# A change to a kernel

A Trainium2 kernel in raw Bass. Each change is traced through the code before it is run; then its result is given, and at the end why.

## The inputs

From the reference program:

~~~python
kernel_name = 'mk_flamingo_gated_d1_seqx_r8_79acd5'
~~~

The reference program's inputs, by name, type and shape:

~~~text
x: float32 [2, 512, 128]
ctx_1024: float32 [2, 154, 128]
g_xattn: float32 [1]
g_ffn: float32 [1]
L0_xattn_Wq: float32 [128, 128]
L0_xattn_Wk: float32 [128, 128]
L0_xattn_Wv: float32 [128, 128]
L0_xattn_Wo: float32 [128, 128]
L0_ffn_Wr: float32 [128, 8]
L0_ffn_W1: float32 [8, 128, 512]
L0_ffn_b1: float32 [8, 512]
L0_ffn_W2: float32 [8, 512, 128]
L0_ffn_b2: float32 [8, 128]
~~~

## The kernel

This version passes the check below. Parts that the changes do not touch are left out, as marked.

~~~python
from contextlib import ExitStack
import concourse.bass as bass
from concourse import mybir
F32 = mybir.dt.float32
F32R = mybir.dt.float32r
BF16 = mybir.dt.bfloat16
F16 = mybir.dt.float16
U32 = mybir.dt.uint32
ALU = mybir.AluOpType
ACT = mybir.ActivationFunctionType
AX = mybir.AxisListType
P = 128
B, S, D = 2, 512, 128
C = 154
H, HD = 16, 8
T = B * S
NT = T // P
# ... lines 18 to 21 left out
E, F = 8, 512
FC = F // P
TOPK = 2
CAP = max(1, int(T * 1.25 / E))
SLOTS = TOPK * CAP
ST = -(-SLOTS // P)
STORED = E - 2
PLACES = (E * SLOTS // P + 1) * P
LAST = SLOTS - (ST - 1) * P
ROW = 132
SCALE = float(HD) ** -0.5
# ... lines 33 to 36 left out
NG = 4 * B
VW = 32
ONES_AT = (2 * HD, HD + 1)
SPLIT_FIRST = 4
# ... lines 41 to 46 stand in the diff
    return [(0, 3, C), (3, 3, C), (6, 3, C), (9, 3, C), (12, 2, C), (14, 2, C)]
def build(nc, x, ctxT, gx, gf, wqT, wkT, wvT, woT, wr, w1, b1T, w2, b2T, out):
    with ExitStack() as stack:
        def sb(name, shape, dt=F32):
            return stack.enter_context(nc.sbuf_tensor(name, shape, dt))
# ... lines 52 to 55 left out
        slots = nc.dram_tensor("slots", (PLACES, ROW), F32, kind="Internal").ap()
        results = nc.dram_tensor("results", (TOPK * T, D), F32, kind="Internal").ap()
        last_results = nc.dram_tensor("last_results", (T, D), F32, kind="Internal").ap()
# ... lines 59 to 70 left out
        slot0 = sb("slot0", [P, ROW])
        identf = sb("identf", [P, P])
# ... lines 73 to 79 left out
        mask_q = sb("mask_q", [P, 4, P], BF16)
        mask_k1 = sb("mask_k1", [P, 32], BF16)
        upto = sb("upto", [P, P], BF16)
# ... lines 83 to 89 stand in the diff
        rstd = sb("rstd", [P, NT])
        shift = sb("shift", [P, NT])
        xn_all = sb("xn_all", [P, 2 * NT * D])
# ... lines 93 to 113 left out
        p0 = p0_all[:, :].rearrange("p (t j q) -> p t j q", t=2, j=4)
        p1 = sb("p1", [P, 2, Q1])
        parts_all = sb("parts_all", [P, E * ST * ROW], F32R)
# ... lines 117 to 126 left out
        rows = sb("rows", [P, NT, ROW])
# ... lines 128 to 140 left out
        table_row = sb("table_row", [P, E, ST])
        share = sb("share", [P, 3, E, ST])
        slot_weight = sb("slot_weight", [P, E, ST])
# ... lines 144 to 148 left out
        xs = parts_all[:, :].bitcast(F32).rearrange("p (e n r) -> p e n r", e=E, n=ST)
        slot_f = sb("slot_f", [P, NT * TOPK])
        place_no = sb("place_no", [P, PICKED, SLOTS])
        half_rows = ON_CHIP * QT * SLOTS
        sel_first = parts_all[:, 0:half_rows].rearrange("p (e t s) -> p e t s", e=ON_CHIP, t=QT)
        sel_last = shared[:, 0:2 * 2 * FC * SLOTS].rearrange("p (e x) -> p e x", e=ON_CHIP)[
            :, :, 0:QT * SLOTS].rearrange("p e (t s) -> p e t s", t=QT)
        rows_part = top[:, :, :, :].rearrange("p t h d -> p (t h d)").rearrange("p (w t d) -> p w t d", w=2, t=NT)
        third_first = sb("third_first", [P, QT, SLOTS], F32R)
        sel_third = [third_first, *(a.rearrange("p (t s) -> p t s", t=2) for a in (
            shared[:, 2 * 2 * FC * SLOTS:(2 * 2 * FC + 2) * SLOTS], q_all[:, 2 * 2 * SLOTS:(2 * 2 + 2) * SLOTS]))]
# ... lines 160 to 163 left out
        xsT = q_all[:, 0:2 * 2 * SLOTS].rearrange("p (t w s) -> p t w s", t=2, w=2)
        hT = late[:, 0:2 * FC * SLOTS].rearrange("p (t c s) -> p t c s", t=2, c=FC)
        hT_part = shared[:, 0:2 * 2 * FC * SLOTS].rearrange("p (t w c s) -> p t w c s", t=2, w=2, c=FC)
# ... lines 167 to 174 left out
        fin = X
        def pick(e, n):
            return w1_all[:, 2 * F * n:2 * F * n + T] if e == STORED else w2_low[:, n].rearrange("p w c d -> p (w c d)")
# ... lines 178 to 183 stand in the diff
            return W1[:, e % 2] if e < SPLIT_FIRST else w_late[:, e - SPLIT_FIRST, 0]
        def w2_whole(e):
            return W2[:, e % 2] if e < SPLIT_FIRST else w_late[:, e - SPLIT_FIRST, 1].rearrange(
                "p (c d) -> p c d", c=FC)
        def w2_part(e):
# ... lines 189 to 195 stand in the diff
        av = psum("av", [P, 512])
        turn = [psum(f"turn{n}", [P, 512]) for n in range(2)]
# ... lines 198 to 203 left out
        consts1, consts2, consts3 = sem("consts1"), sem("consts2"), sem("consts3")
# ... lines 205 to 237 left out
        yT_ps, yT_ready, y_ps, y_ready = sem("yT_ps"), sem("yT_ready"), sem("y_ps"), sem("y_ready")
        back = [sem(f"back{n}") for n in range(2)]
        last_back, last_laid = sem("last_back"), sem("last_laid")
        last_in = [sem(f"last_in{h}") for h in range(2)]
        token_ready, pick_ready, y_split = sem("token_ready"), sem("pick_ready"), sem("y_split")
        sum_ps, sum_copied, sum_turned = sem("sum_ps"), sem("sum_copied"), sem("sum_turned")
        padded, weights_ready, index_ready = sem("padded"), sem("weights_ready"), sem("index_ready")
# ... lines 245 to 260 left out
        def maxima_beside(g, n):
            todo = maxima_todo[sum(shares[:g + 1]):sum(shares[:g + 2])]
# ... lines 263 to 277 left out
        FOLDED, TURNED = (sc[:, 3, :], sc1[:, :]), (sc[:, 0, :], av[:, :])
# ... lines 279 to 284 left out
        def fold_use(pair):
            return sum(t[0] not in ("pack", "turned") for t in turns[:turns.index(("fold", pair)) + 1])
        block = stack.enter_context(nc.Block())
        @block.sync
        def _(sp):
            sp.dma_start(X[:, 0:QT, :], x_d[:, 0:QT, :]).then_inc(x_in[0], 16)
            sp.dma_start(CT[:, :, 0:C], ctxT[:, :, 0:C]).then_inc(ctx_in, 16)
            sp.dma_start(CT[:, :, C:CP], ctxT[:, :, 0:CP - C]).then_inc(ctx_in, 16)
            sp.dma_start(X[:, QT:NT, :], x_d[:, QT:NT, :]).then_inc(x_in[1], 16)
            sp.dma_start(WV[:, :], wvT).then_inc(wv_in, 16)
            sp.wait_ge(zero_ready, 1)
            sp.dma_start(slots.rearrange("(p n) r -> p n r", p=P),
                         slot0[:, :].unsqueeze(1).to_broadcast([P, PLACES // P, ROW])).then_inc(laid, 16)
            def clear_table(g):
                sp.dma_start(res_d[:, g], zeros[:, :].unsqueeze(1).to_broadcast([P, NT, D])).then_inc(laid, 16)
            for g in range(TOPK):
                clear_table(g)
            sp.dma_start(G[:, 0:1], gx.partition_broadcast(P)).then_inc(small_in, 16)
            sp.dma_start(G[:, 1:2], gf.partition_broadcast(P)).then_inc(small_in, 16)
            sp.dma_start(WR[:, :], wr).then_inc(small_in, 16)
            sp.dma_start(B1[:, :, :], b1T).then_inc(small_in, 16)
            sp.dma_start(WO[:, :], woT).then_inc(wo_in, 16)
            sp.dma_start(B2[:, :], b2T).then_inc(wo_in, 16)
            for e in range(E):
                if e == 2:
                    sp.dma_start(last_d, zeros[:, :].unsqueeze(1).to_broadcast([P, NT, D])).then_inc(last_laid, 16)
                if 2 <= e < SPLIT_FIRST:
                    sp.wait_ge(w_split, e - 1)
                if e == SPLIT_FIRST:
                    sp.wait_ge(pv_done, NG - 1)
                if e == SPLIT_FIRST + 2:
                    sp.wait_ge(pv_done, NG)
                sp.dma_start(w1_whole(e), w1[e]).then_inc(w_in[e], 16)
                sp.dma_start(w2_whole(e), w2[e].rearrange("(c p) d -> p c d", p=P)).then_inc(w_in[e], 16)
            sp.wait_ge(sent, 16 * NT * TOPK)
# ... lines 320 to 329 stand in the diff
            sp.wait_ge(h_split, 2 * E)
            sp.wait_ge(last_back, 16 * ST)
            sp.dma_start(last_rows[:, 0:QT], last_d[:, 0:QT]).then_inc(last_in[0], 16)
            n = NT // NPIECES
            for c in range(0, NPIECES, 2):
                sp.wait_ge(fin_ready, c + 1)
                sp.dma_start(out_d[:, n * c:n * c + n, :], fin[:, n * c:n * c + n, :]).then_inc(stored, 16)
            sp.wait_ge(stored, 16 * NPIECES)
        @block.gpsimd
        def _(pool):
            steps = [0]
            def step(ins):
                steps[0] += 1
                ins.then_inc(pool_step, 1)
                pool.wait_ge(pool_step, steps[0])
# ... lines 345 to 348 left out
            pool.memset(identf[:, :], 0.0)
            step(pool.memset(head_mask[:, :, :], 1.0))
            step(pool.affine_select(out=identf[:, :], in_=identf[:, :], compare_op=ALU.not_equal, fill=1.0,
# ... lines 352 to 361 left out
            def packing(dst, part_of):
                for pair, part in enumerate(part_of):
                    m = dst[:, part, :, :, pair, :]
                    last = pool.affine_select(out=m, in_=m, compare_op=ALU.not_equal, fill=1.0, base=0,
                                              pattern=[[-HD, 4], [-32, 4], [-1, HD]], channel_multiplier=1)
                return last
            def root(tiles, n):
                pool.wait_ge(var_ready, n)
                nc.gpsimd.tensor_tensor(rstd[:, slice(*tiles)], mean_var[:, slice(*tiles), 1],
                                        half[:, slice(*tiles)], ALU.pow).then_inc(rstd_ready, 1)
# ... lines 372 to 374 left out
            pool.tensor_copy(identr[:, :], identf[:, :])
            pool.tensor_copy(identb[:, :], identf[:, :]).then_inc(consts2, 1)
# ... lines 377 to 382 left out
            for b in range(B):
                pool.tensor_copy(CT[:, b, CP:P + 4 * 32].rearrange("p (j k) -> p j k", k=32),
                                 CT[:, b, P:CP].unsqueeze(1).to_broadcast([P, 3, 32])).then_inc(ctx_rep, 1)
            def keys_for_max(b, h0):
                pool.tensor_tensor(kTr[:, b, h0:H],
                                   kT_part[:, 0, b, 0:C].unsqueeze(1).to_broadcast([P, H - h0, C]),
                                   head_mask[:, :, :].rearrange("p i j -> p (i j)")[:, h0:H].unsqueeze(2)
                                   .to_broadcast([P, H - h0, C]), ALU.mult).then_inc(kTr_ready, 1)
# ... lines 391 to 411 left out
            for b in range(B):
                pool.tensor_tensor(k1[:, b], k_pack[:, :, b, P:CP].unsqueeze(2).to_broadcast([P, 4, 4, 32]),
                                   block_mask[:, :].unsqueeze(1).unsqueeze(3).to_broadcast([P, 4, 4, 32]),
# ... lines 415 to 421 left out
                      allow_small_or_imprecise_dtypes=True)
            pool.iota(base[:, :, :], pattern=[[CAP, TOPK], [SLOTS, E]], base=-1, channel_multiplier=0,
                      allow_small_or_imprecise_dtypes=True)
# ... lines 425 to 437 stand in the diff
                e = n // 2
                pool.wait_ge(w_in[e], 32)
                w, part = ((w1_whole(e), w1_part[:, e]), (w2_whole(e), w2_part(e)))[n % 2]
                step(pool.tensor_copy(part[:, 0], w))
                last = pool.tensor_tensor(part[:, 1], w, part[:, 0], ALU.subtract)
                if n % 2:
                    last.then_inc(w_split, 1)
            def later_keys(g):
                pool.wait_ge(sc_free, 3 * g + 2)
                m = p0[:, g % 2, :, 0:P]
                pool.affine_select(out=m, in_=m, compare_op=ALU.is_ge, fill=0.0, base=0,
                                   pattern=[[0, 4], [1, P]], channel_multiplier=-1).then_inc(masked, 1)
            def send(k, t, choices=range(TOPK)):
# ... lines 451 to 453 left out
                for c in (TOPK * t + n for n in choices):
                    nc.gpsimd.indirect_dma_start(
                        out=slots, out_offset=bass.IndirectOffsetOnAxis(ap=slot_of[:, c:c + 1], axis=0),
                        in_=rows[:, t, :], in_offset=None,
                        bounds_check=E * SLOTS - 1, oob_is_err=False).then_inc(sent, 16)
            for g in range(NG - 1):
                if g == FIRST_PLACED:
                    root(blocks[0], 3)
                later_keys(g)
                if g < SPLIT_FIRST:
# ... lines 464 to 469 stand in the diff
            pool.wait_ge(laid, 16 * (1 + TOPK))
            pool.wait_ge(consts3, 2)
# ... lines 472 to 478 left out
            for e in range(STORED):
                pool.wait_ge(index_ready, 1 if e <= ON_CHIP else 2)
                pool.wait_ge(y_ready, e + 1)
# ... lines 482 to 489 stand in the diff
                        bounds_check=places - 1, oob_is_err=False).then_inc(landed, 16)
        @block.scalar
        def _(act):
            act.dma_start(WK[:, :], wkT).then_inc(wk_in, 16)
            act.dma_start(WQ[:, :], wqT).then_inc(wq_in, 16)
            def clear(dst, n):
                return act.activation(dst, zeros[:, :].unsqueeze(1).to_broadcast([P, n, D]), ACT.Copy)
# ... lines 497 to 500 left out
            act.activation(kT[:, :, :], sc1[:, 0:B * CP], ACT.Copy).then_inc(kT_ready, 1)
# ... lines 502 to 504 left out
            def high_queries(b):
                act.wait_ge(q_ps, b + 1)
                act.activation(qT[:, 0, b, :], (sc[:, 2, :], sc1[:, :])[b], ACT.Copy).then_inc(q_high, 1)
# ... lines 508 to 510 left out
            for i in range(4):
                act.wait_ge(k_packed_ps, i + 1)
                act.activation(k_pack[:, i], (sc1, av)[i % 2][:, 0:B * CP].rearrange("p (b k) -> p b k", b=B),
                               ACT.Identity, bias=minus_one[:, :]).then_inc(k_packed, 1)
            def place_values():
                act.wait_ge(kv_ps, 2)
                act.wait_ge(zeroed, 1)
                act.activation(v0[:, :, :, 0:HD],
                               av[:, 0:B * D].rearrange("p (b h d) -> p b h d", b=B, h=H),
                               ACT.Copy).then_inc(v_ready, 1)
                for j in range(4):
                    q = slice(32 * j, 32 * j + C1)
                    last_keys = av[q, B * D:2 * B * D].rearrange("p (b j i d) -> p b j i d", b=B, j=4, i=4)
# ... lines 524 to 539 left out
            def copy_values(pair):
                act.wait_ge(pv_done, 2 * pair + 2)
                if pair >= 2:
                    act.wait_ge(turn_full, fold_use(pair - 2))
                pieces = 1 if pair < NG // 2 - 1 else 2
                for n in range(pieces):
                    q = slice(S // pieces * n, S // pieces * (n + 1))
                    act.activation(oT[:, pair % 2, q], av[:, q], ACT.Copy).then_inc(oT_ready, 1)
            def exp_of_difference(k):
                tiles = slice(*blocks[k])
                act.wait_ge(diff_ready, k + 1)
                act.wait_ge(consts3, 2)
                act.activation(rows[:, tiles, D + 1], diff[:, tiles], ACT.Exp).then_inc(ediff_ready, 1)
            for g in range(NG):
# ... lines 554 to 556 left out
                for pair in range(2):
                    heads = slice(2 * pair, 2 * pair + 2)
                    act.wait_ge(sc_full, 3 * g + pair + 1)
                    act.activation(p0[:, t, heads, :], sc[:, heads, :], ACT.Exp,
                                   scale=SCALE).then_inc(sc_free, 1)
                act.wait_ge(sc_full, 3 * g + 3)
                act.activation(p1[:, t, :], sc1[:, 0:Q1], ACT.Exp, scale=SCALE).then_inc(sc_free, 1)
# ... lines 564 to 572 left out
            def copy_attention(h):
                q = slice(2 * P * h, 2 * P * (h + 1))
                act.wait_ge(attnT_ps, h + 1)
                act.activation(attnT[:, q], TURNED[h][:, q], ACT.Copy).then_inc(attnT_ready, 1)
            def normalised(tiles):
                act.wait_ge(shift_ready, 1)
                for t in range(*tiles):
                    act.activation(rows[:, t, 0:D], last_x1(t), ACT.Identity, bias=shift[:, t:t + 1],
                                   scale=rstd[:, t:t + 1]).then_inc(rows_ready, 1)
            def high_of_rows(t0, t1):
                tiles = slice(t0, t1)
                act.wait_ge(rows_ready, 1 + max(0, t1 - QT))
                act.activation(rows_part[:, 0, tiles, :], rows[:, tiles, 0:D], ACT.Copy).then_inc(rows_high, 1)
            def keep_residual(h):
                act.wait_ge(x1_ps, h + 1)
                act.activation(x1[:, slice(*HALVES[h]), :], sc[:, 1 + h, 0:2 * (D + E)].rearrange(
# ... lines 589 to 596 left out
            for pair in HALVES:
                normalised(pair)
                high_of_rows(*pair)
            def high_rows(e):
                act.wait_ge(xsT_ps, e + 1)
                if e >= 2:
                    act.wait_ge(h_ps, FC * (e - 1))
                act.activation(xsT[:, e % 2, 0, :], gathered(e), ACT.Copy).then_inc(xsT_high, 1)
# ... lines 605 to 612 stand in the diff
            def hidden(e):
                if e >= 2:
                    act.wait_ge(h_split, 2 * e - 2)
                for c in range(FC):
                    act.wait_ge(h_ps, FC * e + c + 1)
                    act.activation(hT[:, e % 2, c, :], sc[:, c, 0:SLOTS], ACT.Gelu,
                                   bias=B1[:, e, c:c + 1]).then_inc(h_ready, 1)
                    if e >= ON_CHIP and c == 1:
                        act.wait_ge(h_ready, FC * e + 2)
                        act.wait_ge(yT_ps, e - 1)
                        act.activation(hT_part[:, e % 2, 0, 0:2, 0:SLOTS], hT[:, e % 2, 0:2, :],
# ... lines 624 to 634 left out
            for e in range(ON_CHIP, E):
                if e + 1 < E:
                    high_rows(e + 1)
                hidden(e)
# ... lines 639 to 645 stand in the diff
            add_bias(E - 1)
            act.wait_ge(h_split, 2 * E)
            act.wait_ge(last_back, 16 * ST)
# ... lines 649 to 657 left out
        def _(pe):
            uses, full = [0], [0]
            occupied = [None, None]
            def bank(reader=None):
# ... lines 662 to 665 left out
                if reader is None:
# ... lines 667 to 675 left out
            for n in (4, 4, 2):
                pe.matmul(sc[:, 3, 0:n * P].rearrange("p (n d) -> p n d", n=n), zeros[:, :],
                          zeros[:, :].unsqueeze(1).to_broadcast([P, n, P]), start=True, stop=True,
# ... lines 679 to 681 left out
            pe.matmul(sc1[:, 0:B * CP], WK[:, :], CT[:, :, 0:CP], start=True, stop=True).then_inc(kv_ps, 1)
            def queries(b):
# ... lines 684 to 686 left out
                pe.matmul((sc[:, 2, :], sc1[:, :])[b], WQ[:, :], xnT[:, b, :], start=True,
                          stop=True).then_inc(q_ps, 1)
            def turn_rows(b):
                pe.wait_ge(xn_ready, b + 1)
                for t in range(QT):
                    mm = pe.transpose(sc[:, b, t * P:t * P + P], xn[:, QT * b + t, :], identf[:, :])
# ... lines 693 to 702 left out
            def pack_keys(i):
                if i >= 2:
                    pe.wait_ge(k_packed, i - 1)
                for part in range(2):
                    mm = pe.matmul((sc1, av)[i % 2][:, 0:B * CP],
# ... lines 708 to 738 left out
            def scores(g):
# ... lines 740 to 743 left out
                for j in range(4):
                    q = slice(32 * j, 32 * j + 32)
# ... lines 746 to 749 left out
            def last_scores(g):
# ... lines 751 to 753 left out
                pe.matmul(sc1[:, 0:Q1], k1[:, b, i].rearrange("p j k -> p (j k)"), q_pack[:, i, b, P:S],
# ... lines 755 to 757 left out
            def values(g):
# ... lines 759 to 763 left out
                for j in range(4):
                    at = VW * (4 * j + i) - HD * (i % 2)
# ... lines 766 to 768 left out
            def last_values(g):
                b, i = divmod(g, 4)
                at = 4 * VW * i - HD * (i % 2)
                pe.matmul(av[:, P:S], v1[:, b].rearrange("p i j d -> p (i j d)")[:, at:at + 4 * VW], p1[:, g % 2, :],
                          start=False, stop=True, skip_group_check=True).then_inc(pv_done, 1)
            def fold_parts(pair):
                pe.wait_ge(oT_ready, pair + 1)
# ... lines 776 to 873 left out
            for g in range(NG + 1):
# ... lines 875 to 890 left out
                if g == 5:
                    fill(av[:, :], 3)
# ... lines 893 to 938 left out
            def add_rows(h):
                tiles = slice(*HALVES[h])
                o = sc[:, 1 + h, 0:2 * (D + E)].rearrange("p (t c) -> p t c", t=2)
                pe.wait_ge(router_ready, 3)
                pe.matmul(o[:, :, 0:D], identf[:, :], X[:, tiles, :], start=True, stop=False, skip_group_check=True)
                pe.matmul(o[:, :, D:D + E], identf[:, :], given[:, tiles, :], start=False, stop=False,
                          skip_group_check=True)
            def fold_half(h):
                pe.wait_ge(oT_ready, NG // 2 + h)
                for t in range(2 * h, 2 * h + 2):
                    mm = pe.transpose(FOLDED[h][:, t * P:t * P + P], oT[:, 1, t * P:t * P + P], identf[:, :])
                mm.then_inc(fold_ps, 1)
            def turn_attention(h):
                pe.wait_ge(attn_ready, h + 1)
                for t in range(2 * h, 2 * h + 2):
                    mm = pe.transpose(TURNED[h][:, t * P:t * P + P], attn[:, t].rearrange("p n d -> p (n d)"),
                                      identf[:, :])
# ... lines 956 to 978 left out
            def gather(e):
                ps = turn[(e + 1) % 2]
                pe.wait_ge(xs_in[e], 16)
                if e < ON_CHIP + 2:
# ... lines 983 to 991 stand in the diff
                    pe.wait_ge(w_split, e + 1)
                else:
                    pe.wait_ge(w_late_split, e - SPLIT_FIRST + 1)
                for c in range(FC):
# ... lines 996 to 999 left out
                    for wp, xp in ((0, 0), (1, 0), (0, 1)):
                        pe.wait_ge(xsT_ready if xp else xsT_high, e + 1)
                        mm = pe.matmul(sc[:, c, 0:SLOTS], w1_part[:, e, wp, c * P:c * P + P],
                                       xsT[:, e % 2, xp, :], start=(wp == xp == 0), stop=(xp == 1))
                    mm.then_inc(h_ps, 1)
                    if then_gather is not None and c == 1:
                        gather(then_gather)
                    if finished is not None and c == FC - 2:
                        turn_results(finished)
            def down(e, chunks=range(FC)):
                ps = (sc1, av)[e % 2][:, 0:SLOTS]
# ... lines 1011 to 1018 left out
                if chunks[-1] == FC - 1:
                    mm.then_inc(yT_ps, 1)
# ... lines 1021 to 1028 stand in the diff
            fill(sc[:, 3, :], 4)
            up(0)
            gather_on_chip(1, 1)
# ... lines 1032 to 1038 left out
            for e in range(ON_CHIP, E):
                if ON_CHIP < e < E - 1:
                    gather(e + 1)
# ... lines 1042 to 1051 stand in the diff
                                       start=(e == STORED and n == part == 0),
                                       stop=(e == E - 1 and n == ST - 1 and part == 1), skip_group_check=True)
                if e == E - 1 and pieces[-1] == ST - 1:
                    mm.then_inc(sum_ps, 1)
            def turn_sums(h):
                pe.wait_ge(sum_copied, h + 1)
                pe.wait_ge(h_ready, FC * E)
                for n in range(QT):
                    mm = pe.transpose(sc[:, h, n * P:n * P + P], sumT[:, h, n * P:n * P + P], identf[:, :])
                mm.then_inc(sum_turned, 1)
            turn_results(E - 2)
# ... lines 1063 to 1069 stand in the diff
            for h in range(2):
                turn_sums(h)
        @block.vector
        def _(dve):
            steps, uses, banks, norms = [0], [0], [0], [0]
            def step(ins):
                steps[0] += 1
                ins.then_inc(vec_step, 1)
                dve.wait_ge(vec_step, steps[0])
# ... lines 1079 to 1085 left out
            def statistics(tiles, src):
                for t in range(*tiles):
                    last = dve.bn_stats(stats[:, t, :], src[:, t, :])
                step(last)
                for t in range(*tiles):
                    last = dve.bn_aggr(mean_var[:, t, :], stats[:, t, :])
                step(last)
                v = mean_var[:, slice(*tiles), 1]
                dve.tensor_scalar(v, v, EPS, None, ALU.add).then_inc(var_ready, 1)
            def layernorm(tiles, src, dst, ready):
                norms[0] += 1
                dve.wait_ge(rstd_ready, norms[0])
                for t in range(*tiles):
                    last = dve.tensor_scalar(dst[:, t, 0:D], src[:, t, :], mean_var[:, t, 0:1],
                                             rstd[:, t:t + 1], ALU.subtract, ALU.mult)
                last.then_inc(ready, 1)
# ... lines 1102 to 1107 left out
            def normalise(pair):
                ps = bank()[:, :].rearrange("p (n d) -> p n d", d=VW)
                step(dve.reciprocal(inv[:, pair], ps[:, :, 2 * HD:2 * HD + 2]))
                dve.tensor_tensor(attn[:, :, pair % 2].rearrange("p t (j r d) -> p t j r d", j=4, r=2),
                                  ps[:, :, 0:2 * HD].rearrange("p (t j) (r d) -> p t j r d", t=QT, r=2),
                                  inv[:, pair].rearrange("p (t j) r -> p t j r", t=QT).unsqueeze(4)
                                  .to_broadcast([P, QT, 4, 2, HD]),
                                  ALU.mult).then_inc(turn_free, 1)
            def router(part):
# ... lines 1117 to 1120 left out
                else:
                    tiles = slice(QT * part, QT * part + QT)
                    if part == 0:
                        dve.tensor_copy(WOR[:, :], ps[:, QT * E:QT * E + E])
                    dve.tensor_tensor(given[:, tiles, :], ps[:, 0:QT * E].rearrange("p (t e) -> p t e", e=E),
                                      std[:, tiles].unsqueeze(2).to_broadcast([P, QT, E]),
# ... lines 1127 to 1129 left out
            def add_first(h):
                tiles = slice(2 * h, 2 * h + 2)
# ... lines 1132 to 1136 left out
            def largest(k):
                for t in range(*blocks[k]):
                    last = dve.max(best[:, t, :], logits[:, t, :])
                return last
            def largest_at(k):
                for t in range(*blocks[k]):
                    last = dve.max_index(best_at[:, t, :], best[:, t, :], logits[:, t, :])
                return last
            def mark(k):
# ... lines 1146 to 1148 left out
                dve.tensor_tensor(onehot[:, t0:t1],
                                  expert_no[:, :].unsqueeze(1).unsqueeze(2).to_broadcast([P, n, TOPK, E]),
                                  best_at[:, t0:t1, 0:TOPK].unsqueeze(3).to_broadcast([P, n, TOPK, E]),
                                  ALU.is_equal).then_inc(onehot_ready, 1)
                dve.tensor_tensor(diff[:, t0:t1], best[:, t0:t1, 1], best[:, t0:t1, 0], ALU.subtract)
            def places_of_experts(k):
                t0, t1 = blocks[k]
                n = t1 - t0
                cols = slice(TOPK * t0, TOPK * t1)
                dve.wait_ge(onehot_ready, k + 1)
                step(dve.tensor_tensor(picked[:, cols, :].rearrange("p (t k) e -> p t (k e)", k=TOPK),
                                       onehot[:, t0:t1].rearrange("p t k e -> p t (k e)"),
                                       base[:, :, :].rearrange("p k e -> p (k e)").unsqueeze(1)
                                       .to_broadcast([P, n, TOPK * E]), ALU.mult))
# ... lines 1163 to 1168 left out
            def normalise_half(h):
                n = slice(8 * h, 8 * h + 8)
# ... lines 1171 to 1173 left out
                dve.tensor_tensor(attn[:, 2 * h:2 * h + 2, 1].rearrange("p t (j r d) -> p t j r d", j=4, r=2),
                                  ps[:, :, 0:2 * HD].rearrange("p (t j) (r d) -> p t j r d", t=2, r=2),
                                  inv[:, 3, n].rearrange("p (t j) r -> p t j r", t=2).unsqueeze(4)
                                  .to_broadcast([P, 2, 4, 2, HD]),
                                  ALU.mult).then_inc(attn_ready, 1)
            def choose_last():
                tiles = range(*blocks[1])
                for h, pair in enumerate(HALVES):
# ... lines 1182 to 1184 left out
                    for t in range(*pair):
                        last = dve.max(best[:, t, :], last_logits(t))
                step(last)
                for t in tiles:
                    last = dve.bn_aggr(mean_var[:, t, :], stats[:, t, :])
# ... lines 1190 to 1192 left out
                for t in tiles:
                    last = dve.max_index(best_at[:, t, :], best[:, t, :], last_logits(t))
# ... lines 1195 to 1197 left out
            def select_rows(k, e, first=0, last_one=QT, done=True):
# ... lines 1199 to 1206 left out
                last = dve.tensor_tensor(part.rearrange("p t (c s) -> p t c s", c=TOPK),
# ... lines 1208 to 1211 left out
                if done:
                    last.then_inc(sel_ready, 1)
# ... lines 1214 to 1218 left out
            def scale_difference(k):
                tiles = slice(*blocks[k])
                dve.tensor_tensor(diff[:, tiles], diff[:, tiles], rstd[:, tiles], ALU.mult).then_inc(diff_ready, 1)
            def place(k):
                t0, t1 = blocks[k]
                cols = slice(TOPK * t0, TOPK * t1)
# ... lines 1225 to 1231 left out
                dve.tensor_scalar(over[:, cols], rank[:, cols], float(CAP), FAR, ALU.is_gt, ALU.mult)
# ... lines 1233 to 1248 left out
            dve.tensor_tensor(kTr[:, 0, 0:FIRST_HEADS],
                              kT_part[:, 0, 0, 0:C].unsqueeze(1).to_broadcast([P, FIRST_HEADS, C]),
                              head_mask[:, :, :].rearrange("p i j -> p (i j)")[:, 0:FIRST_HEADS].unsqueeze(2)
                              .to_broadcast([P, FIRST_HEADS, C]), ALU.mult).then_inc(kTr_first, 1)
            layernorm((QT, NT), X, xn, xn_ready)
            def low_queries(b):
                dve.wait_ge(q_high, b + 1)
                dve.tensor_tensor(qT[:, 1, b, :], (sc[:, 2, :], sc1[:, :])[b], qT[:, 0, b, :],
# ... lines 1257 to 1262 left out
            def last_later_keys(pair):
                heads = slice(2 * pair, 2 * pair + 2)
                m = p0[:, (NG - 1) % 2, heads, 0:P]
                dve.wait_ge(sc_free, 3 * NG - 2 + pair)
                dve.scalar_tensor_tensor(m, m, FINITE, upto[:, :].unsqueeze(1).to_broadcast([P, 2, P]),
                                         ALU.min, ALU.mult).then_inc(last_masked, 1)
            for g in range(NG + 1):
# ... lines 1270 to 1290 left out
                if g == FIRST_PLACED:
# ... lines 1292 to 1294 left out
                    layernorm(blocks[0], x1, rows, rows_ready)
# ... lines 1296 to 1301 left out
                if g == 1:
                    dve.wait_ge(rstd_ready, 2)
                    dve.tensor_tensor(std[:, :], mean_var[:, :, 1], rstd[:, :], ALU.mult)
                    dve.tensor_scalar(centre[:, :], identf[:, :], -1.0 / D, None, ALU.add).then_inc(centre_ready, 1)
# ... lines 1306 to 1319 left out
            last_tiles = slice(*blocks[1])
# ... lines 1321 to 1324 left out
            for n, pair in enumerate(HALVES):
                select_rows(1, 0, 2 * n, 2 * n + 2)
                low_of_rows(1 + n, *pair)
# ... lines 1328 to 1340 stand in the diff
            def low_rows(e):
                dve.wait_ge(xsT_high, e + 1)
                dve.tensor_tensor(xsT[:, e % 2, 1, :], gathered(e), xsT[:, e % 2, 0, :],
                                  ALU.subtract).then_inc(xsT_ready, 1)
# ... lines 1345 to 1355 stand in the diff
                if e >= 2:
                    dve.wait_ge(yT_ps, e - 1)
                for c in chunks:
# ... lines 1359 to 1361 left out
                        dve.wait_ge(h_high, e - ON_CHIP + 1)
                    else:
# ... lines 1364 to 1370 stand in the diff
                dve.tensor_tensor(w2_part(e)[:, 1], w2_whole(e), w2_part(e)[:, 0],
                                  ALU.subtract).then_inc(w_late_split, 1)
            def mark_tokens(e, n):
                dve.wait_ge(token_ready, 1)
                dve.tensor_scalar(pick(e, n)[:, :], token_row[:, :], xs[:, e, n, D:D + 1], None,
                                  ALU.is_equal).then_inc(pick_ready, 1)
# ... lines 1377 to 1383 stand in the diff
            select_rows(1, 1, 0, 2, False)
            low_rows(0)
# ... lines 1386 to 1395 left out
            results_and_weights(slice(0, 3))
# ... lines 1397 to 1406 left out
            results_and_weights(slice(3, E))
# ... lines 1408 to 1413 left out
            low_rows(7)
            mark_tokens(6, 0)
# ... lines 1416 to 1422 stand in the diff
            mark_tokens(7, 0)
            results_out(7)
            split_results(7)
            mark_tokens(7, 1)
            mark_tokens(7, 2)
            for h in range(2):
                tiles = slice(QT * h, QT * h + QT)
# ... lines 1430 to 1433 left out
            for c in range(NPIECES):
                tiles = slice(n * c, n * c + n)
                h, at = divmod(n * c, QT)
                if at == 0:
                    whole = slice(QT * h, QT * h + QT)
# ... lines 1439 to 1441 left out
                dve.tensor_tensor(fin[:, tiles, :], fin[:, tiles, :], sc[:, h, at * P:(at + n) * P].rearrange(
                    "p (n d) -> p n d", n=n), ALU.add).then_inc(fin_ready, 1)
def kernel(x, ctx_1024, g_xattn, g_ffn, L0_xattn_Wq, L0_xattn_Wk, L0_xattn_Wv, L0_xattn_Wo,
# ... lines 1445 to 1449 left out
    arrays = {
        "x": np.reshape(x, (T, D)),
# ... lines 1452 to 1469 left out
    out = nc.dram_tensor("out", (T, D), F32, kind="ExternalOutput").ap()
# ... lines 1471 to 1473 left out
~~~

## The check

Each version is built for the chip and then run in the instruction-level simulator with its race detector on. The run must end, and the outputs must be finite and agree with the reference within bounds. A version can fail by a data race, a semaphore race, a deadlock, NaN or inf, wrong values, a read of memory that it has not written, or a refusal by the build. The simulator fills memory that was never written with NaN and refuses most reads of bytes that still belong to an earlier tile.

## Change 1, to the kernel above

~~~diff
--- before.py
+++ after.py
@@ -41,6 +41,17 @@
 ON_CHIP = 2
 PICKED = 3
 PRODUCTS = ((0, 0), (0, 1), (1, 0))
+BEHIND = (1, 3, 7)
+def tiles_of(e):
+    return ST - 1 if e + 1 in BEHIND else ST
+def tiles_picked(e, n):
+    return sum(tiles_of(u) for u in range(STORED, e)) + n + 1
+def tiles_sent(e):
+    return sum(tiles_of(u) for u in range(e % 2, e, 2))
+def pieces_of_rows(e):
+    if e not in BEHIND:
+        return [(0, 0, P, 0), (1, 0, P, P), (2, 0, LAST, 2 * P)]
+    return [(0, LAST, P, 0), (1, 0, P, LAST), (2, 0, P, LAST + P)]
 def groups_of_heads(qt):
     if qt == 0:
         return [(4 * n, 4, P) for n in range(4)]
@@ -83,7 +94,7 @@
         ones = sb("ones", [P, P], BF16)
         expert_no = sb("expert_no", [P, E])
         base = sb("base", [P, TOPK, E])
-        chosen_first = sb("chosen_first", [P, ST])
+        chosen_first = sb("chosen_first", [P, E, ST])
         half = sb("half", [P, NT])
         stats = sb("stats", [P, NT, 6])
         mean_var = sb("mean_var", [P, NT, 2])
@@ -178,6 +189,8 @@
         y_part = [pick(e, ST)[:, 0:2 * ST * D].rearrange("p (w n d) -> p w n d", w=2, n=ST)
                   for e in range(STORED, E)]
         SELECTED = {(0, 0): 1, (1, 0): 2, (0, 1): 3, (1, 1): 5, (2, 0): 6, (2, 1): 7}
+        def yT_at(e):
+            return 0 if e % 2 == 0 else SLOTS if e in BEHIND else ST * P
         def gathered(e):
             return ((sc1, av)[e] if e < ON_CHIP else turn[(e + 1) % 2])[:, 0:SLOTS]
         def w1_whole(e):
@@ -189,7 +202,7 @@
             return w2_low[:, e] if e < SPLIT_FIRST else w2_high[:, e - SPLIT_FIRST]
         y = p1[:, :, :].rearrange("p t (n d) -> p t n d", d=D)
         gelu_first = sb("gelu_first", [P, 1])
-        yT = sb("yT", [P, 2, ST * P])
+        yT = sb("yT", [P, 2 * ST * P])
         result_of = sb("result_of", [P, E, ST], U32)
         sc = psum("sc", [P, 4, 512])
         sc1 = psum("sc1", [P, 512])
@@ -320,10 +333,11 @@
             sp.wait_ge(xsT_ps, ON_CHIP)
             for e in (PICKED, *range(PICKED), *range(PICKED + 1, E)):
                 r = slice(0, ROW) if e >= PICKED else slice(D, ROW)
-                sp.dma_start(xs[:, e, :, r], slots[e * SLOTS:e * SLOTS + ST * P, r].rearrange(
+                at = e * SLOTS - (LAST if e in BEHIND else 0)
+                sp.dma_start(xs[:, e, :, r], slots[at:at + ST * P, r].rearrange(
                     "(n p) r -> p n r", p=P)).then_inc(xs_in[e], 16)
             for n in range(2):
-                sp.wait_ge(back[n], 16 * ST * (STORED // 2 - n))
+                sp.wait_ge(back[n], 16 * tiles_sent(STORED - n))
             for h in range(2):
                 tiles = slice(QT * h, QT * h + QT)
                 sp.dma_start(choice_rows[:, 0, tiles], res_d[:, 0, tiles]).then_inc(choice_in[0][h], 16)
@@ -425,13 +439,6 @@
             pool.iota(place_no[:, :, :], pattern=[[SLOTS, PICKED], [1, SLOTS]], base=0, channel_multiplier=0,
                       allow_small_or_imprecise_dtypes=True)
             pool.memset(rows[:, :, D:ROW], 0.0)
-            pool.memset(chosen_first[:, 0:1], 1.0)
-            step(pool.memset(chosen_first[:, 1:ST], 0.0))
-            step(pool.memset(chosen_first[0:CAP - P, 1:2], 1.0))
-            pool.memset(table_row[:, :, 0:1], 0.0)
-            step(pool.memset(table_row[:, :, 1:ST], float(T)))
-            step(pool.memset(table_row[:, STORED - 1, :], 0.0))
-            step(pool.memset(table_row[0:CAP - P, :, 1:2], 0.0))
             pool.iota(rows[:, :, D], pattern=[[1, NT]], base=0, channel_multiplier=NT,
                       allow_small_or_imprecise_dtypes=True).then_inc(consts3, 1)
             def split_weights(n):
@@ -464,6 +471,20 @@
                     split_weights(2 * g)
                     split_weights(2 * g + 1)
                 if g == SPLIT_FIRST:
+                    pool.memset(chosen_first[:, :, 0:1], 1.0)
+                    pool.memset(chosen_first[:, :, 1:ST], 0.0)
+                    pool.memset(table_row[:, :, 0:1], 0.0)
+                    step(pool.memset(table_row[:, :, 1:ST], float(T)))
+                    for pair in (slice(1, 4, 2), slice(7, 8)):
+                        pool.memset(chosen_first[0:LAST, pair, 0:1], 0.0)
+                        pool.memset(table_row[0:LAST, pair, 0:1], float(T))
+                        pool.memset(chosen_first[0:CAP - LAST, pair, 1:2], 1.0)
+                        pool.memset(table_row[0:CAP - LAST, pair, 1:2], 0.0)
+                    for rest in (slice(0, 7, 2), slice(5, 6)):
+                        pool.memset(chosen_first[0:CAP - P, rest, 1:2], 1.0)
+                        last = pool.memset(table_row[0:CAP - P, rest, 1:2], 0.0)
+                    step(last)
+                    step(pool.memset(table_row[:, STORED - 1, :], 0.0))
                     pool.wait_ge(pool_step, steps[0])
                     pool.iota(token_row, pattern=[[1, NT], [NT, P]], base=0, channel_multiplier=0,
                               allow_small_or_imprecise_dtypes=True).then_inc(token_ready, 1)
@@ -482,8 +503,8 @@
                 table, places, landed = (results, TOPK * T, back[e % 2]) if e < STORED - 1 else (last_results, T, last_back)
                 if e == STORED - 1:
                     pool.wait_ge(last_laid, 16)
-                for n in range(ST):
-                    m = P if n < ST - 1 else LAST
+                for n in range(tiles_of(e)):
+                    m = P if n < ST - 1 or e in BEHIND else LAST
                     nc.gpsimd.indirect_dma_start(
                         out=table, out_offset=bass.IndirectOffsetOnAxis(ap=result_of[0:m, e, n:n + 1], axis=0),
                         in_=y[0:m, e % 2, n, :], in_offset=None,
@@ -605,8 +626,8 @@
             def add_bias(e):
                 act.wait_ge(yT_ps, e + 1)
                 if e >= 2:
-                    act.wait_ge(y_ps, e - 1)
-                act.activation(yT[:, e % 2, 0:SLOTS], (sc1, av)[e % 2][:, 0:SLOTS], ACT.Identity,
+                    act.wait_ge(y_ps, e if e - 1 in BEHIND else e - 1)
+                act.activation(yT[:, yT_at(e):yT_at(e) + SLOTS], (sc1, av)[e % 2][:, 0:SLOTS], ACT.Identity,
                                bias=B2[:, e:e + 1]).then_inc(yT_ready, 1)
             act.activation(gelu_first[:, :], G[:, 0:1], ACT.Gelu)
             act.wait_ge(wo_in, 32)
@@ -639,7 +660,7 @@
                 if e > ON_CHIP:
                     add_bias(e - 1)
             for n in range(2):
-                act.wait_ge(back[n], 16 * ST * (STORED // 2 - n))
+                act.wait_ge(back[n], 16 * tiles_sent(STORED - n))
             for h in range(2):
                 tiles = slice(QT * h, QT * h + QT)
                 act.dma_start(choice_rows[:, 1, tiles], res_d[:, 1, tiles]).then_inc(choice_in[1][h], 16)
@@ -983,9 +1004,8 @@
                     pe.wait_ge(turn_free, full[0])
                 else:
                     pe.wait_ge(xsT_ready, e - 1)
-                for n in range(ST):
-                    m = P if n < ST - 1 else LAST
-                    mm = pe.transpose(ps[:, n * P:n * P + m], xs[0:m, e, n, 0:D], identf[0:m, 0:m])
+                for n, p0, p1, at in pieces_of_rows(e):
+                    mm = pe.transpose(ps[:, at:at + p1 - p0], xs[p0:p1, e, n, 0:D], identf[p0:p1, p0:p1])
                 mm.then_inc(xsT_ps, 1)
             def up(e, finished=None, then_gather=None):
                 if e < SPLIT_FIRST:
@@ -1021,8 +1041,9 @@
             def turn_results(e):
                 pe.wait_ge(yT_ready, e + 1)
                 pe.wait_ge(padded, 1)
-                for n in range(ST):
-                    mm = pe.transpose((sc1, av)[e % 2][:, n * P:n * P + P], yT[:, e % 2, n * P:n * P + P],
+                at = yT_at(e) - (LAST if e in BEHIND else 0)
+                for n in range(tiles_of(e)):
+                    mm = pe.transpose((sc1, av)[e % 2][:, n * P:n * P + P], yT[:, at + n * P:at + (n + 1) * P],
                                       identf[:, :])
                 mm.then_inc(y_ps, 1)
             gather_first()
@@ -1042,10 +1063,11 @@
                 up(e, 1 if e == ON_CHIP else e - 2 if e >= ON_CHIP + 2 else None, PICKED if e == ON_CHIP else None)
                 if e > ON_CHIP:
                     down(e - 1)
-            def pick_results(e, h, pieces=range(ST)):
+            def pick_results(e, h, pieces=None):
+                pieces = range(tiles_of(e)) if pieces is None else pieces
                 for n in pieces:
-                    pe.wait_ge(y_split, ST * (e - STORED) + n + 1)
-                    pe.wait_ge(pick_ready, ST * (e - STORED) + n + 1)
+                    pe.wait_ge(y_split, tiles_picked(e, n))
+                    pe.wait_ge(pick_ready, tiles_picked(e, n))
                     for part in range(2):
                         mm = pe.matmul(turn[h][:, :], y_part[e - STORED][:, part, n, :],
                                        pick(e, n)[:, h * QT * P:(h + 1) * QT * P],
@@ -1063,7 +1085,7 @@
             down(E - 1)
             pick_results(E - 2, 0, range(1))
             turn_results(E - 1)
-            pick_results(E - 2, 0, range(1, ST))
+            pick_results(E - 2, 0, range(1, tiles_of(E - 2)))
             pick_results(E - 2, 1)
             for h in range(2):
                 pick_results(E - 1, h)
@@ -1328,13 +1350,13 @@
             def results_and_weights(batch):
                 for e in range(batch.start, batch.stop):
                     dve.wait_ge(xs_in[e], 16)
+                dve.wait_ge(token_ready, 1)
                 second = xs[:, batch, :, D + 1]
-                in_row = [P, batch.stop - batch.start, ST]
                 dve.tensor_tensor(result_of[:, batch, :], xs[:, batch, :, D], table_row[:, batch, :],
                                   ALU.add).then_inc(index_ready, 1)
                 dve.tensor_scalar(share[:, 0, batch, :], second, 1.0, None, ALU.add)
                 step(dve.tensor_tensor(share[:, 1, batch, :], second,
-                                       chosen_first[:, :].unsqueeze(1).to_broadcast(in_row), ALU.max))
+                                       chosen_first[:, batch, :], ALU.max))
                 step(dve.reciprocal(share[:, 2, batch, :], share[:, 0, batch, :]))
                 dve.scalar_tensor_tensor(slot_weight[:, batch, :], share[:, 1, batch, :], gate[:, 1:2],
                                          share[:, 2, batch, :], ALU.mult, ALU.mult).then_inc(weights_ready, 1)
@@ -1345,11 +1367,12 @@
             def results_out(e):
                 dve.wait_ge(y_ps, e + 1)
                 dve.wait_ge(weights_ready, 1 if e <= ON_CHIP else 2)
+                n = tiles_of(e)
                 if 2 <= e < STORED:
-                    dve.wait_ge(back[e % 2], 16 * ST * (e // 2))
-                dve.tensor_tensor(y[:, e % 2, :, :] if e < STORED else y_part[e - STORED][:, 0],
-                                  (sc1, av)[e % 2][:, 0:ST * D].rearrange("p (n d) -> p n d", d=D),
-                                  slot_weight[:, e, :].unsqueeze(2).to_broadcast([P, ST, D]),
+                    dve.wait_ge(back[e % 2], 16 * tiles_sent(e))
+                dve.tensor_tensor(y[:, e % 2, 0:n, :] if e < STORED else y_part[e - STORED][:, 0, 0:n],
+                                  (sc1, av)[e % 2][:, 0:n * D].rearrange("p (n d) -> p n d", d=D),
+                                  slot_weight[:, e, 0:n].unsqueeze(2).to_broadcast([P, n, D]),
                                   ALU.mult).then_inc(y_ready, 1)
             def split_hidden(e, chunks=range(0, FC, 2)):
                 t = e % 2
@@ -1364,7 +1387,7 @@
                         step(dve.tensor_copy(hT_part[:, t, 0, c:c + 2, 0:SLOTS], h))
                     dve.tensor_tensor(hT_part[:, t, 1, c:c + 2, 0:SLOTS], h, hT_part[:, t, 0, c:c + 2, 0:SLOTS],
                                       ALU.subtract).then_inc(h_split, 1)
-            dve.memset(yT[:, :, SLOTS:ST * P], 0.0).then_inc(padded, 1)
+            dve.memset(yT[:, 2 * SLOTS:2 * ST * P], 0.0).then_inc(padded, 1)
             def low_weights(e):
                 dve.wait_ge(w_high, e - SPLIT_FIRST + 1)
                 dve.tensor_tensor(w1_part[:, e, 1], w1_whole(e), w1_part[:, e, 0], ALU.subtract)
@@ -1377,7 +1400,7 @@
             def split_results(e):
                 i = e - STORED
                 dve.wait_ge(y_ready, e + 1)
-                for n in range(ST):
+                for n in range(tiles_of(e)):
                     dve.scalar_tensor_tensor(y_part[i][:, 1, n], (sc1, av)[e % 2][:, n * D:(n + 1) * D],
                                              slot_weight[:, e, n:n + 1], y_part[i][:, 0, n], ALU.mult,
                                              ALU.subtract).then_inc(y_split, 1)
@@ -1416,7 +1439,6 @@
             mark_tokens(6, 1)
             split_hidden(6)
             results_out(5)
-            mark_tokens(6, 2)
             split_hidden(7)
             results_out(6)
             split_results(6)
~~~

### Trace

1. Hunks in order, with T=1024, CAP=160, SLOTS=320, ST=3, STORED=6, LAST=64.
 - Helpers `BEHIND`, `tiles_of`, `tiles_picked`, `tiles_sent`, `pieces_of_rows`.
 - `chosen_first` grows to [P,8,3].
 - `yT_at`; `yT` becomes a flat [P,768].
 - SP: `xs` loads begin at `at`; `back` totals change.
 - Pool: the memsets of `chosen_first` and `table_row` move from before `consts3` to `g == SPLIT_FIRST`; scatter loop counts change.
 - ACT: `add_bias` wait and slice; `back` totals.
 - PE: `gather` pieces, `turn_results`, `pick_results` counts and ranges.
 - DVE: `results_and_weights`, `results_out`, `yT` memset, `split_results`, one `mark_tokens` removed.

2. Helper values. `tiles_of` is 2 for e=0,2,6 and 3 otherwise. Experts 1, 3, 7 load from `e*SLOTS-64`, so their tile 0 holds slots 256..319 of e-1 on partitions 0..63 and own slots 0..63 on partitions 64..127. Tiles 1 and 2 hold own slots 64..191 and 192..319. For e=1 the rows are 256..639; for e=7 they are 2176..2559, inside PLACES = 2688. Every slot of the pairs is covered once.

3. Do the masks match those places? First choices are slots below 160. For a BEHIND expert, tile 0 partitions 0..63 are second choices (`chosen_first` 0, `table_row` T), 64..127 are first, and tile 1 is first on 160-64 = 96 partitions: `chosen_first[0:CAP - LAST, pair, 1:2]`. Otherwise tile 1 is first on 32 partitions. `slice(1,4,2)`, `slice(7,8)` give 1,3,7; `slice(0,7,2)`, `slice(5,6)` give 0,2,4,6,5. `table_row[:, 5]` is zeroed last for `last_results`. The values agree.

4. Are the overlapping Pool memsets ordered? Base fills end in `step(pool.memset(table_row[:, :, 1:ST], float(T)))`. Each Q7 core takes its instructions in order, and completion needs all eight, so that wait covers the fills before it. The partial memsets touch disjoint cells; `step(last)` precedes the row-5 memset, which is itself stepped. The `token_row` iota then raises `token_ready`. All starts are partition 0.

5. Does the reader of the moved masks still wait? `consts3` no longer covers them. The printed reader is `results_and_weights`, and its new `dve.wait_ge(token_ready, 1)` precedes both uses. Could that wait hang? Pool reaches g=4 through `later_keys` and weight splits, which print no wait on `index_ready` or `weights_ready`, so no cycle appears. `chosen_first[:, batch, :]` has the same [P,n,3] shape as `second`.

6. `gather` for e=3 and 7: pieces are (tile 0, rows 64..127, at 0), (tile 1, at 64), (tile 2, at 192), filling 0..319 in slot order. The first transpose reads `xs[64:128]` against `identf[64:128, 64:128]`; both operands start at partition 64, a start the Trainium skill allows for row tiles (0/32/64/96). Could it collide in the bank with the next piece as a different row tile? The next piece contracts all 128 rows, including rows 64..127, and the matmuls start and complete in program order; it is not a disjoint row tile running beside it. The loop names `p0`, `p1` are local to `gather`, whose printed body does not use the outer tiles.

7. `yT` layout. Even experts write 0..319. Experts 1,3,7 write 320..639; expert 5 writes 384..703. `turn_results(1)` begins at 320-64 = 256 and reads 256..639: the tail of expert 0, then expert 1. Experts 3 and 7 likewise follow 2 and 6. Expert 5 reads 384..767, whose last 64 columns are memset zero. Expert 4 reads 0..383; 320..383 hold expert 3's values, finite and already ordered through `yT_ready` reaching 5. Those rows land on partitions 64..127 of tile 2, and only `m = LAST` rows are sent. Nothing unwritten is read: experts 0 and 2 read 0..255 only.

8. Overwrites of `yT`. `add_bias(2)` waits `y_ps` 2 and `add_bias(4)` waits 4, so the borrowed tails are consumed by turns 1 and 3 first. `add_bias(3)` waits 2, covering turn 1. `add_bias(5)` waits 4, covering turn 3 (256..639); turn 4 reads only to 383, disjoint from 384. `add_bias(6)` waits 5, covering turn 4. `add_bias(7)` waits 6, covering turn 5; turn 6 reads 0..255. Expert 5's write to 640..703 against the DVE memset: every turn waits `padded`, so `y_ps` 4 orders it.

9. Does the tighter `add_bias` wait deadlock? Turn 1 is inside `up(2)`, ahead of `down(2)`. Turn 3 is inside `up(5)`, before `down(4)`, and needs `add_bias(3)`, which ACT issues in its trip e=4. `add_bias(4)` comes in trip e=5. `add_bias(1)` must sit in left-out lines before the loop; its order with turn 1 is not altered by the diff. No cycle is seen.

10. Scatter counts. `back[0]` receives 2+2+3 = 7 DMAs, `back[1]` 3+3 = 6. `results_out(2)` waits 32, (3) 48, (4) 64, (5) 96; the ends wait `tiles_sent(6)` = 7 → 112 and `tiles_sent(5)` = 6 → 96. `last_back` gets `tiles_of(5)` = 3 → 48, as its readers ask. BEHIND tiles send all 128 partitions; mixed choices index `T+token` and `token`, so an expert-0 second choice and an expert-1 first choice cannot coincide.

11. Experts 6 and 7. `y_split` counts 2 then 3, and `pick_ready` gets (6,0),(6,1),(7,0),(7,1),(7,2). `tiles_picked(6,n)` = n+1; `tiles_picked(7,n)` = 2+n+1, up to 5. The matmul start at (6,0,part 0) and stop at (7,2,part 1) remain. Tile (7,0) supplies expert 6's tail through matching `xs` tokens and `yT` rows. `y_part[0]` tile 2 is neither written nor read.

12. Slices in `results_out` are [P,n,128] on all three operands. `slot_weight` for borrowed rows uses `chosen_first` 0 with expert e-1's own row data, so the same number as before. Space grows by 84 bytes per partition; the total cannot be formed here.

13. No fault was found. The riskiest new access is the borrowed read of `yT[:, 256:320]` by `turn_results(1)` and `(3)`, closed by `act.wait_ge(y_ps, e if e - 1 in BEHIND else e - 1)`. What remains uncertain is the left-out code around `down` and the unprinted space total. A pass is forecast.

Verdict before the run: it passes the check (chance of passing: 88 in 100).

### Result

The version failed with a data race.

~~~text
RaceCondition: Single-core race (core 0)
WRITE(rows) without proper synchronization with prior op WRITE(rows) which is Pool instruction #59, but this WRITE is only synchronized with Pool instructions through #53.
Prior Instruction I-225 :  PL Memset out=[dt.float32@rows_set+128:[[1056, 128], [132, 8], [1, 4]]] mode=Const constant=0 
Current Instruction I-226 :  PL Iota out=[dt.float32@rows_set+128:[[1056, 128], [132, 8]]] pattern=[[1, 8]] base=0 channel_multiplier=8  update:S[consts3]++1
~~~

## Trying a fix

The message names two Pool writes of `rows`. The prior one, #59, is the memset of `[1, 4]` at column 128, `pool.memset(rows[:, :, D:ROW], 0.0)`. The current one is the `rows[:, :, D]` iota that raises `consts3`, ordered after Pool only through #53. D is 128, so the iota rewrites a column which the memset zeroes. Before the change, `step(pool.memset(chosen_first[:, 1:ST], 0.0))` and the stepped memsets after it stood between them, and those waits also covered the earlier `rows` memset. The hunk that moved them to `g == SPLIT_FIRST` removed every wait from the pair. A repair needs a completion wait between the two writes. Stepping the first write supplies it, covers the unstepped Pool instructions before it as the old steps did, and leaves the masks where the change put them. The moved fills have their own steps.

~~~diff
--- before.py
+++ after.py
@@ -439,5 +439,5 @@
             pool.iota(place_no[:, :, :], pattern=[[SLOTS, PICKED], [1, SLOTS]], base=0, channel_multiplier=0,
                       allow_small_or_imprecise_dtypes=True)
-            pool.memset(rows[:, :, D:ROW], 0.0)
+            step(pool.memset(rows[:, :, D:ROW], 0.0))
             pool.iota(rows[:, :, D], pattern=[[1, NT]], base=0, channel_multiplier=NT,
                       allow_small_or_imprecise_dtypes=True).then_inc(consts3, 1)
~~~

`step` raises `pool_step` on the memset and makes Pool wait for it, so the iota comes after every zero has landed. The counter in `steps` stays consistent, no cross-engine wait is added and no space is taken. The remaining risk is a second fault hidden by this early stop, in the shifted tiles, the partition-64 transpose or left-out code. The counts and the `yT` ranges agree on recount, so a pass is likely. Chance of passing: 87 in 100.

The patched version passed the check.

The run confirms that the wait on the `rows` memset removes the reported race and that the whole check then ends clean; the patched version was not run on a chip. The patch cures the fault as the check states it, by a real wait rather than by quieting the check. It gives up only the overlap of that memset with the Pool instructions after it and keeps every part of the change. The printed code shows no other place to mend.

## Why change 1 failed

The rule that decides the case comes from the message: the race detector asks for a wait between two overlapping Pool writes and does not accept program order alone. What protected these lines before the change was the removed `step(...)` calls, five among seven memsets. Each made Pool wait for `pool_step`, and so also for the unstepped memset before it.

On a chip, harm is unlikely. Both operands start at partition 0 and span 128, so each Q7 core writes the same own partitions in both, and the Trainium skill's TensorE page calls GPSIMD strict FIFO per Q7. The GPSIMD page's hazard is a different core's partitions. Not run on a chip.

The trace in hindsight. Step 1 recorded that "the memsets of `chosen_first` and `table_row` move", but no step listed the waits leaving with them. Step 4 checked ordering only among the memsets at their new site, and step 5 only the moved masks' reader. The old site was never revisited.

The diff showed it. Its context lines print `pool.memset(rows[:, :, D:ROW], 0.0)` just before the removed block and `pool.iota(rows[:, :, D], ...)` just after, with the five removed `step(` calls between. The printed definition of `step` contains the `wait_ge`. Column D lies in `D:ROW`, so the overlap needed no hidden line.

Step 13's finding of no fault and its forecast of a pass were thus wrong, and the riskiest spot it named was not the one that failed. The counts in steps 2, 8, 10 and 11 recompute correctly, and the patched version passed with them unchanged.

To carry over. When a block of Pool instructions wrapped in completion waits is moved away, check the instructions that become neighbours at the old place: an unwaited write before it and an overlapping write after it may have relied on those waits.
